# A change to a kernel

A Trainium2 kernel in raw Bass. Each change is traced through the code before it is run; then its result is given, and at the end why.

## The inputs

The reference program's inputs, by name, type and shape:

~~~text
x: float32 [4, 512, 128]
ctx_1024: float32 [4, 77, 128]
mask_BxSxS2_ff1: float32 [4, 512, 77]
mask_BxS2_bf0: bool [4, 77]
mask_BxS2_bf1: bool [4, 77]
g_xattn: float32 [4]
g_ffn: float32 [4]
L0_xattn_Wq: float32 [128, 128]
L0_xattn_bq: float32 [128]
L0_xattn_Wk: float32 [128, 128]
L0_xattn_bk: float32 [128]
L0_xattn_Wv: float32 [128, 128]
L0_xattn_bv: float32 [128]
L0_ffn_W_fc: float32 [512, 128]
L0_ffn_ln_w: float32 [512]
L0_ffn_ln_b: float32 [512]
L0_ffn_W_proj: float32 [128, 512]
L1_xattn_Wq: float32 [128, 128]
L1_xattn_bq: float32 [128]
L1_xattn_Wk: float32 [128, 128]
L1_xattn_bk: float32 [128]
L1_xattn_Wv: float32 [128, 128]
L1_xattn_bv: float32 [128]
L1_xattn_Wo: float32 [128, 128]
L1_xattn_bo: float32 [128]
L1_xattn_logit_scale: float32 [16]
L1_xattn_bias_table: float32 [257, 16]
L1_ffn_gate_w: float32 [128, 64]
L1_ffn_gate_b: float32 [64]
L1_ffn_w1: float32 [64, 128, 512]
L1_ffn_b1: float32 [64, 512]
L1_ffn_w2: float32 [64, 512, 128]
L1_ffn_b2: float32 [64, 128]
L2_xattn_ln_x_g: float32 [128]
L2_xattn_ln_x_b: float32 [128]
L2_xattn_ln_l_g: float32 [128]
L2_xattn_ln_l_b: float32 [128]
L2_xattn_qn_g: float32 [64]
L2_xattn_kn_g: float32 [64]
L2_xattn_Wq: float32 [128, 1024]
L2_xattn_Wkv: float32 [128, 2048]
L2_xattn_Wout: float32 [1024, 128]
L2_xattn_bout: float32 [128]
L2_ffn_router_w: float32 [128, 8]
L2_ffn_w1: float32 [8, 128, 352]
L2_ffn_v1: float32 [8, 128, 352]
L2_ffn_w2: float32 [8, 352, 128]
L2_ffn_bias: float32 [128]
L3_xattn_Wq: float32 [128, 128]
L3_xattn_Wk: float32 [128, 128]
L3_xattn_Wv: float32 [128, 128]
L3_xattn_Wo: float32 [128, 128]
L3_xattn_q_norm_w: float32 [8]
L3_xattn_k_norm_w: float32 [8]
L3_ffn_Wg: float32 [16, 128]
L3_ffn_We_gate: float32 [16, 64, 128]
L3_ffn_We_up: float32 [16, 64, 128]
L3_ffn_We_down: float32 [16, 128, 64]
L3_ffn_Ws_gate: float32 [256, 128]
L3_ffn_Ws_up: float32 [256, 128]
L3_ffn_Ws_down: float32 [128, 256]
L3_ffn_Wsg: float32 [1, 128]
~~~

## The kernel

This version passes the check below. Parts that the changes do not touch are left out, as marked.

~~~python
from contextlib import ExitStack, contextmanager
import concourse.bass as bass
import numpy as np
from concourse import mybir
F32 = mybir.dt.float32
BF16 = mybir.dt.bfloat16
I32 = mybir.dt.int32
U32 = mybir.dt.uint32
ALU = mybir.AluOpType
ACT = mybir.ActivationFunctionType
AX = mybir.AxisListType
B, S, D = 4, 512, 128
# ... lines 13 to 17 left out
H, DH = 16, 8
# ... lines 19 to 91 left out
def layer_norm(c, name, pieces, loads=None, scratch=None, eps=LN_EPS):
# ... lines 93 to 95 left out
    with ExitStack() as ctx, c.phase():
# ... lines 97 to 101 left out
        centred, squared, var_ready, logged, rstd_ready, normed, shifted = (
            c.sem(f"{name}_{s}") for s in ("centred", "squared", "var_ready", "logged", "rstd_ready", "normed", "shifted"))
        with nc.Block() as block:
# ... lines 105 to 109 left out
            def _(pe):
# ... lines 111 to 115 left out
                for i, (src, _, w, _, _) in enumerate(pieces):
                    if i >= 4:
                        pe.wait_ge(normed, i - 3)
# ... lines 119 to 124 left out
            def _(act):
                def scale(i):
                    w, (factor, addend) = pieces[i][2:4]
                    act.wait_ge(var_ready, i + 1)
                    if i >= 2:
                        act.wait_ge(normed, i - 1)
                    nc.scalar.activation(lnv[:, i % 2, :w], var[:, i % 4, :w], ACT.Ln, bias=addend,
# ... lines 132 to 145 left out
            def _(dve):
                shifts = 0
                for i, (_, dst, w, _, affine) in enumerate(pieces):
                    dve.wait_ge(rstd_ready, i + 1)
                    if affine is None:
                        nc.vector.tensor_tensor(dst, cen[:, i % 4, :w], rstd[:, i % 2, :w],
                                                ALU.mult).then_inc(normed, 1)
# ... lines 153 to 156 left out
                    nc.vector.scalar_tensor_tensor(out=dst, in0=cen[:, i % 4, :w], scalar=gain, in1=rstd[:, i % 2, :w],
                                                   op0=ALU.mult, op1=ALU.mult).then_inc(normed, 1)
                    dve.wait_ge(normed, i + 1)
                    nc.vector.tensor_scalar(dst, dst, shift, None, ALU.add).then_inc(shifted, 1)
                    shifts += 1
                dve.wait_ge(normed, n)
# ... lines 163 to 175 left out
def ternary_ffn(c, name, gate, weights, more_loads):
# ... lines 177 to 181 left out
    with ExitStack() as ctx, c.phase():
# ... lines 183 to 195 left out
        sp_, sq_, ssum = sb("sp", [P, S]), sb("sqq", [P, S]), sb("ssum", [P, 2, S])
# ... lines 197 to 201 left out
        (centred, squared, var_ready, logged, rstd_ready, normed) = (
            sem(n) for n in ("centred", "squared", "var_ready", "logged", "rstd_ready", "normed"))
# ... lines 204 to 210 left out
        with nc.Block() as block:
# ... lines 212 to 215 left out
            def _(pe):
                def up(n):
# ... lines 218 to 220 left out
                    if j == 0:
                        pe.wait_ge(normed, b + 1)
# ... lines 223 to 282 left out
            def _(act):
                def scale(b):
                    act.wait_ge(var_ready, b + 1)
                    if b >= 2:
                        act.wait_ge(normed, b - 1)
                    nc.scalar.activation(lnv[:, b % 2, :], HP[:, b % 2, :], ACT.Ln, bias=LN_EPS).then_inc(logged, 1)
# ... lines 289 to 317 left out
                def root(i, j):
                    act.wait_ge(var_made, j)
                    nc.scalar.activation(lv[:, i:j, :], v[:, i:j, :], ACT.Ln, bias=LN_EPS).then_inc(v_log, 1)
# ... lines 321 to 327 left out
            def _(dve):
                def normal(b):
                    dve.wait_ge(rstd_ready, b + 1)
                    nc.vector.tensor_tensor(c.xn[:, tokens(b)], CY[:, b, :], rstd[:, b % 2, :],
                                            ALU.mult).then_inc(normed, 1)
# ... lines 333 to 523 left out
def sorted_glu_moe(c, name, gate, more_loads):
# ... lines 525 to 529 left out
    with ExitStack() as whole, c.phase():
# ... lines 531 to 537 left out
        with ExitStack() as ctx:
# ... lines 539 to 552 left out
            with ExitStack() as own:
# ... lines 554 to 586 left out
                (centred, squared, var_ready, logged, rstd_ready, normed) = (
                    sem(n) for n in ("centred", "squared", "var_ready", "logged", "rstd_ready", "normed"))
# ... lines 589 to 593 left out
                with nc.Block() as block:
# ... lines 595 to 607 left out
                    def _(pe):
# ... lines 609 to 614 left out
                        def route(b):
                            pe.wait_ge(normed, b + 1)
# ... lines 617 to 664 left out
                    def _(act):
# ... lines 666 to 670 left out
                        def scale(b):
                            act.wait_ge(var_ready, b + 1)
                            if b >= 2:
                                act.wait_ge(normed, b - 1)
                            nc.scalar.activation(lnv[:, b % 2, :], VAR[:, b % 2, :], ACT.Ln,
# ... lines 676 to 706 left out
                    def _(dve):
                        def normal(b):
                            dve.wait_ge(rstd_ready, b + 1)
                            nc.vector.tensor_tensor(c.xn[:, tokens(b)], CEN[:, b, :], rstd[:, b % 2, :],
                                                    ALU.mult).then_inc(normed, 1)
# ... lines 712 to 1051 left out
def shared_moe(c, name, gate, weights, out):
# ... lines 1053 to 1056 left out
    with ExitStack() as ctx, c.phase():
# ... lines 1058 to 1083 left out
        (centred, squared, var_ready, logged, rstd_ready, normed, pair_made) = (
            sem(n) for n in ("centred", "squared", "var_ready", "logged", "rstd_ready", "normed", "pair_made"))
# ... lines 1086 to 1100 left out
        with nc.Block() as block:
# ... lines 1102 to 1118 left out
            def _(pe):
# ... lines 1120 to 1125 left out
                def route(first, last, bank):
                    pe.wait_ge(normed, last)
# ... lines 1128 to 1168 left out
                for n in range(N):
                    b, u = divmod(n, U)
                    if n < 2:
                        pe.wait_ge(normed, 2 * n + 2)
# ... lines 1173 to 1204 left out
            def _(act):
                def scale(b):
                    act.wait_ge(var_ready, b + 1)
                    if b >= 2:
                        act.wait_ge(normed, b - 1)
                    nc.scalar.activation(lnv[:, b % 2, :], BP[:, b % 2, :], ACT.Ln, bias=LN_EPS).then_inc(logged, 1)
# ... lines 1211 to 1248 left out
            def _(dve):
                steps = 0
                def normal(b):
                    dve.wait_ge(rstd_ready, b + 1)
                    nc.vector.tensor_tensor(c.xn[:, tokens(b)], GU[:, b, :], rstd[:, b % 2, :],
                                            ALU.mult).then_inc(normed, 1)
# ... lines 1255 to 1318 left out
                def spread(n):
# ... lines 1320 to 1346 left out
                for n in range(N):
# ... lines 1348 to 1357 left out
                    spread(n)
# ... lines 1359 to 1397 left out
def capacity_moe(c, name, gate, ring):
# ... lines 1399 to 1402 left out
    with ExitStack() as whole, c.phase():
# ... lines 1404 to 1408 left out
        with ExitStack() as ctx:
# ... lines 1410 to 1421 left out
            with ExitStack() as own:
# ... lines 1423 to 1445 left out
                (centred, squared, var_ready, logged, rstd_ready, normed) = (
                    sem(n) for n in ("centred", "squared", "var_ready", "logged", "rstd_ready", "normed"))
# ... lines 1448 to 1456 left out
                with nc.Block() as block:
# ... lines 1458 to 1468 left out
                    def _(pe):
# ... lines 1470 to 1475 left out
                        def route(b):
                            pe.wait_ge(normed, b + 1)
# ... lines 1478 to 1540 left out
                    def _(act):
# ... lines 1542 to 1546 left out
                        def scale(b):
                            act.wait_ge(var_ready, b + 1)
                            if b >= 2:
                                act.wait_ge(normed, b - 1)
                            nc.scalar.activation(lnv[:, b % 2, :], VAR[:, b % 2, :], ACT.Ln,
# ... lines 1552 to 1592 left out
                    def _(dve):
                        def normal(b):
                            dve.wait_ge(rstd_ready, b + 1)
                            nc.vector.tensor_tensor(c.xn[:, tokens(b)], CEN[:, b, :], rstd[:, b % 2, :],
                                                    ALU.mult).then_inc(normed, 1)
# ... lines 1598 to 1889 left out
def latent_attention(c, name, gate):
    nc, d = c.nc, c.dram
    NP, HD, NK = 8, 64, 5
    R = B * NP
    RAW, HS = 3, S // 2
    with ExitStack() as ctx, c.phase():
# ... lines 1896 to 1902 left out
        Wq, Wk, Wv = (sb(n, [P, NP * P]) for n in ("Wq", "Wk", "Wv"))
        Wo = sb("Wo", [P, NP, P])
# ... lines 1905 to 1907 left out
        ones64 = sb("ones64", [P, HD])
# ... lines 1909 to 1914 left out
        knc, kncb = sb("knc", [P, NP, B * SK]), sb("kncb", [P, NP, B * SK], BF16)
        V = sb("V", [P, 2, QT, S])
        Vc = sb("Vc", [P, B, NP * P])
        sq, clip, lnn, rn = (sb(n, [P, 2, S]) for n in ("sq", "clip", "lnn", "rn"))
        rms_rows, den_rows = sb("rms_rows", [P, HS]), sb("den_rows", [P, HS])
# ... lines 1920 to 1925 left out
        lnd, rden = sb("lnd", [P, S]), sb("rden", [P, S])
        on = sb("on", [P, NP, S])
# ... lines 1928 to 1930 left out
        MS, QK = ps("MS", [P, 2, S]), ps("QK", [P, 2, S])
        DEN, O = MS[:, 0, :], MS[:, 1, :]
        QP, KP = QK[:, 0, :], QK[:, 1, :]
        turned, first_turned = DEN[:, 0:S // 2].bitcast(BF16), SP[:, 0, 0:S // 2].bitcast(BF16)
# ... lines 1935 to 1937 left out
        PIECES = [(c.xT[:, b * S:(b + 1) * S], c.xn[:, b * S:(b + 1) * S], S, twice, 2, TP[:, 0, :] if b == 0 else DEN,
# ... lines 1939 to 1944 left out
        def n_sq(i):
            return on[:, 2 + i % 2, :]
        def n_ln(i):
            return on[:, 4 + i % 2, :]
        def n_rs(i):
            return on[:, 6 + i % 2, :]
# ... lines 1951 to 1956 left out
        def roots_of(g):
            return on[:, 0:2, :] if g == 1 else rn[:, :, :]
# ... lines 1959 to 1962 left out
        (q_ready, k_ready, q_squared, k_squared, ms_ready, ms_clipped, ms_log, ms_rms, q_normed, k_normed, q_cast,
         k_cast) = (sem(n) for n in (
            "q_ready", "k_ready", "q_squared", "k_squared", "ms_ready", "ms_clipped", "ms_log", "ms_rms", "q_normed",
            "k_normed", "q_cast", "k_cast"))
        q_spread, k_spread, den_spread, o_kept = (sem(n) for n in ("q_spread", "k_spread", "den_spread", "o_kept"))
        (c_ready, c_squared, cs_ready, c_clipped, c_log, c_rms, c_normed, c_cast) = (sem(n) for n in (
            "c_ready", "c_squared", "cs_ready", "c_clipped", "c_log", "c_rms", "c_normed", "c_cast"))
        (v_ready, v_copied, s_ready, s_used, nm_made, nm_turned, negm_ready, t_ready, p_ready, added, summed, pv_done,
         den_made, den_log, den_ready, o_normed, y_ready, x_updated) = (sem(n) for n in (
            "v_ready", "v_copied", "s_ready", "s_used", "nm_made", "nm_turned", "negm_ready", "t_ready", "p_ready",
            "added", "summed", "pv_done", "den_made", "den_log", "den_ready", "o_normed", "y_ready", "x_updated"))
        FIRST_V = QT + 1
        def half(h):
            return slice(HD * h, HD * h + HD)
        def k_squares(g):
            return 2 * g + 2 if g < RAW else 2 * RAW + g - RAW + 1
        def width(k):
            return SK if k == 0 else P
        def keys_of(r, k):
            b, p = divmod(r, NP)
            if k == 0:
                return lambda h: knc[half(h), p, b * SK:(b + 1) * SK]
            return lambda h: kn[half(h), r % 4, (k - 1) * P:k * P]
        def values_of(r, k):
            b, p = divmod(r, NP)
            g = r // 4
            if k == 0:
                return lambda h: Vc[0:SK, b, p * P + HD * h:p * P + HD * h + HD]
            at = (p % 4) * P
            return lambda h: V[:, g % 2, k - 1, at + HD * h:at + HD * h + HD]
        def group(r):
            return r // 4 + 1
        def has_values(r):
            return 0 <= r and group(r) < R // 4
        def v_count(r):
            return min(r + 1, R - 4)
        with nc.Block() as block:
            @block.sync
            def _(sp):
                sp.dma_start(vec[:, :], d["A2_vec"]).then_inc(vec_in, 16)
                for dst, src in ((Wq, "A2_Wq"), (Wk, "A2_Wk")):
                    sp.dma_start(dst[:, :], d[src]).then_inc(qk_in, 16)
                sp.dma_start(rowm[0:SK, :], d["rowmask2"]).then_inc(masks_in, 16)
                sp.dma_start(keym[:, :], d["keymask2"].partition_broadcast(P)).then_inc(masks_in, 16)
# ... lines 2007 to 2034 stand in the diff
                    src, _, w, _, _, bank, _ = PIECES[i]
                    if i == 2:
                        pe.wait_ge(ms_clipped, 3)
                    if i >= 3:
                        pe.wait_ge(n_normed, i)
                    nc.tensor.matmul(bank[:, 0:w], c.center[:, :], src, start=True, stop=True).then_inc(n_centred, 1)
                def variance(i):
                    w, bank = PIECES[i][2], PIECES[i][6]
                    pe.wait_ge(n_squared, i + 1)
                    if i >= 3:
                        pe.wait_ge(n_logged, i)
                    nc.tensor.matmul(bank[:, 0:w], c.mean[:, :], n_sq(i)[:, 0:w], start=True,
                                     stop=True).then_inc(n_var, 1)
                def project(g):
                    b, p = divmod(g, NP)
# ... lines 2050 to 2052 left out
                    if g >= 3:
                        pe.wait_ge(k_normed, g)
# ... lines 2055 to 2058 left out
                def means(g):
# ... lines 2060 to 2062 left out
                    if g >= RAW:
                        for j in range(2):
                            for n in range(2):
                                at = 32 * (2 * j + n)
                                mm = nc.tensor.matmul(MS[at:at + 32, 0, 0:HS], blk[:, HD - 16:HD + 16],
                                                      mine[:, j, n * HS:(n + 1) * HS], start=True, stop=True)
                        mm.then_inc(ms_ready, 1)
                        return
                    for h in range(2):
                        nc.tensor.matmul(MS[half(h), 0, :], ones64[half(h), :], mine[half(h), 0, :], start=True,
                                         stop=True)
                        mm = nc.tensor.matmul(MS[half(1 - h), 1, :], ones64[half(h), :], mine[half(h), 1, :],
# ... lines 2075 to 2103 left out
                def first_values(i):
                    bank = (DEN, O, QP, KP, QP)[i]
                    if i == 0:
                        pe.wait_ge(v_in, 16)
                        pe.wait_ge(ms_clipped, 1)
# ... lines 2109 to 2119 left out
                def later_values(i):
                    b, j = divmod(i, 2)
                    pe.wait_ge(k_normed, i + 4)
                    nc.tensor.matmul(KP[0:SK, :], cn[:, b * SK:(b + 1) * SK], Wv[:, j * S:(j + 1) * S], start=True,
                                     stop=True).then_inc(later_ready, 1)
                def maxima(g, u):
                    b, p = divmod(g, NP)
# ... lines 2127 to 2135 left out
                    if u == QT and g < NP:
                        pe.wait_ge(c_cast, p // 2 + 1)
                    if u < QT:
                        for h in range(2):
                            mm = nc.tensor.matmul(SP[:, h, :], qnb[half(h), g % 4, u * P:(u + 1) * P],
                                                  knb[half(h), g % 4, :], start=True, stop=True)
                    else:
                        for h in range(2):
                            nc.tensor.matmul(SP[:, h, 0:QT * SK].rearrange("q (t k) -> q t k", t=QT),
                                             c.onesb[half(h), :],
                                             negQ[half(h), b:b + 1, :].broadcast_to([HD, QT, SK]),
                                             start=True, stop=False, skip_group_check=True)
                        for t in range(QT):
                            for h in range(2):
                                mm = nc.tensor.matmul(SP[:, h, t * SK:(t + 1) * SK],
                                                      qnb[half(h), g % 4, t * P:(t + 1) * P],
                                                      kncb[half(h), p, b * SK:(b + 1) * SK],
# ... lines 2153 to 2160 left out
                def scores(r, k):
                    n, keys = width(k), keys_of(r, k)
                    if k == 0 and r < NP:
# ... lines 2164 to 2166 left out
                    for h in range(2):
                        if r or k:
                            pe.wait_ge(p_ready, (r * NK + k - 1) * 2 + h + 1)
                        nc.tensor.matmul(TP[0:n, h, :], keys(h), qn[half(h), r % 4, :], start=True, stop=False)
                    if k == 0:
                        pe.wait_ge(negm_ready, r + 1)
                    for h in range(2):
                        nc.tensor.matmul(TP[0:n, h, :], c.onesb[half(h), 0:n], negm[half(h), r % 2, :],
                                         start=False, stop=True).then_inc(t_ready, 1)
                def values(r, k):
                    n, of = width(k), values_of(r, k)
                    if k == 0:
                        if r:
                            pe.wait_ge(o_kept, r)
                        if r >= 4:
                            pe.wait_ge(v_copied, v_count(r - r % 4 - 1))
                    pe.wait_ge(p_ready, (r * NK + k) * 2 + 2)
                    for h in range(2):
                        mm = nc.tensor.matmul(O[half(h), :], of(h), prob[0:n, 2 * k + h, :],
                                              start=k == 0, stop=k == NK - 1)
                    mm.then_inc(pv_done, 1)
                def sums(r):
                    pe.wait_ge(summed, 2 * r + 2)
                    for h in range(2):
                        if r == R - 1:
# ... lines 2192 to 2198 stand in the diff
                def make_values(r):
                    g, j = group(r), r % 4
                    b = g // 2
                    pe.wait_ge(q_normed, min(r + 4, R))
                    nc.tensor.matmul(QP[:, :], c.xn[:, b * S + j * P:b * S + (j + 1) * P],
                                     Wv[:, (g % 2) * S:(g % 2 + 1) * S], start=True, stop=True).then_inc(v_ready, 1)
                def output(b, bank, pairs):
                    if bank is O:
                        pe.wait_ge(o_kept, (b + 1) * NP)
                    for p in pairs:
                        pe.wait_ge(o_normed, b * NP + p + 1)
                        mm = nc.tensor.matmul(bank[:, :], Wo[:, p, :], on[:, p, :], start=p == 0, stop=p == NP - 1)
                    if p == NP - 1:
# ... lines 2212 to 2228 left out
                pe.wait_ge(q_normed, 1)
                pe.wait_ge(k_normed, 1)
# ... lines 2231 to 2236 left out
                pe.wait_ge(ms_clipped, 2)
# ... lines 2238 to 2256 left out
                for r in range(R):
                    b, p = divmod(r, NP)
                    for s in range(NK):
                        scores(r, s)
                        if s < NK - 1 and r + 1 < R:
                            maxima(r + 1, s + 1)
                        if s == NK - 1 and r + 2 < R:
                            maxima(r + 2, 0)
                        if s == 0 and r == 0:
                            variance(4)
                        if s == (0 if r else 1) and r + 3 < R:
                            if has_values(r - 1):
                                pe.wait_ge(v_copied, v_count(r - 1))
                            if r == 0:
                                pe.wait_ge(first_q, 2)
# ... lines 2272 to 2287 stand in the diff
                            else:
                                for k in range(3):
                                    values(r, k)
                        if s == 4:
                            if r + 1 < R:
                                if r:
                                    pe.wait_ge(den_log, r)
                                elif r + 3 < R:
                                    pe.wait_ge(ms_clipped, r + 4)
                                turn(r + 1)
                            if has_values(r):
                                make_values(r)
                            if 0 < r < 2 * B:
                                later_values(r)
                            if p == 0 and b:
                                pe.wait_ge(x_updated, b)
                                for k in range(3):
                                    values(r, k)
                values(R - 1, 3)
                values(R - 1, 4)
                sums(R - 1)
                pe.wait_ge(k_normed, R)
                output(B - 1, KP, range(NP))
            @block.scalar
            def _(act):
# ... lines 2313 to 2318 left out
                def scale_x(i):
# ... lines 2320 to 2323 left out
                    nc.scalar.activation(n_ln(i)[:, 0:w], bank[:, 0:w], ACT.Ln, bias=addend,
# ... lines 2325 to 2333 left out
                def square_k(g):
# ... lines 2335 to 2337 left out
                    if g >= RAW:
# ... lines 2339 to 2341 left out
                    for h in range(2):
                        nc.scalar.activation(squares_of(g)[half(1 - h), 1, :], raw_bank(g)[half(h), 1, :], ACT.Square)\
                            .then_inc(k_squared, 1)
                def rms(g):
                    act.wait_ge(ms_clipped, g + 1)
                    if g in (1, 2):
                        act.wait_ge(ms_rms, g)
                    if g >= RAW:
                        nc.scalar.activation(lnn[:, 0, 0:HS], clip[:, 0, 0:HS], ACT.Ln).then_inc(ms_log, 1)
                        act.wait_ge(ms_log, g + 1)
                        act.wait_ge(q_normed, g)
                        act.wait_ge(k_normed, g)
                        nc.scalar.activation(rms_rows[:, :], lnn[:, 0, 0:HS], ACT.Exp, scale=-0.5)\
                            .then_inc(ms_rms, 1)
                        return
                    nc.scalar.activation(lnn[:, :, :], clip[:, :, :], ACT.Ln).then_inc(ms_log, 1)
                    act.wait_ge(ms_log, g + 1)
                    if g == 2:
                        act.wait_ge(q_normed, 1)
                        act.wait_ge(k_normed, 1)
                    nc.scalar.activation(roots_of(g), lnn[:, :, :], ACT.Exp, scale=-0.5).then_inc(ms_rms, 1)
# ... lines 2363 to 2367 left out
                def rms_context(i):
# ... lines 2369 to 2371 left out
                    nc.scalar.activation(acc[:, :, 0:CW], c_clip(i), ACT.Ln).then_inc(c_log, 1)
# ... lines 2373 to 2384 left out
                def exponentials(r, k):
                    n, b = width(k), r // NP
# ... lines 2387 to 2393 left out
                                act.wait_ge(added, (r - 1) * 6 + (4, 2, 2, 6)[k])
                            else:
                                act.wait_ge(summed, 2 * r)
                        elif k in (1, 2):
                            act.wait_ge(cs_ready, 4)
                        elif k >= 3:
                            act.wait_ge(c_normed, 4)
                        nc.scalar.activation(prob[0:n, 2 * k + h, :], TP[0:n, h, :], ACT.Exp,
                                             bias=rowneg[0:n, b:b + 1] if k == 0 else 0.0).then_inc(p_ready, 1)
                def copy_values(r):
                    g, j = group(r), r % 4
                    act.wait_ge(v_ready, FIRST_V + r + 1)
# ... lines 2406 to 2416 stand in the diff
                    act.wait_ge(den_log, r + 1)
                    act.wait_ge(o_normed, r)
                    nc.scalar.activation(rden[:, :], lnd[:, :], ACT.Exp, scale=-1.0).then_inc(den_ready, 1)
                nc.scalar.preload_act_table_set(LOG_EXP)
                square_x(0)
                square_x(1)
                scale_x(0)
                scale_x(1)
                square_q(0)
                square_k(0)
                square_context(0)
                rms(0)
# ... lines 2429 to 2446 left out
                scale_x(3)
                rms_context(3)
                square_x(4)
                for r in range(R):
                    if r and has_values(r - 1):
                        copy_values(r - 1)
                    if 1 < r <= 2 * B:
                        keep_later(r - 1)
                    for k in range(NK):
                        exponentials(r, k)
                        if r == 0 and k == 0:
                            scale_x(4)
# ... lines 2459 to 2465 stand in the diff
                denominators(R - 1)
            @block.vector
            def _(dve):
                def clip_means(g):
# ... lines 2470 to 2475 stand in the diff
                        return
                    nc.vector.tensor_scalar(clip[:, :, :], MS[:, :, :], 1.0 / HD, 1e-16, ALU.mult,
# ... lines 2478 to 2491 stand in the diff
                                                   in1=rn[:, 1, :], op0=ALU.mult, op1=ALU.mult).then_inc(k_normed, 1)
                def clip_context(i):
                    dve.wait_ge(cs_ready, i + 1)
                    if i >= 2:
                        dve.wait_ge(c_normed, i - 1)
                    nc.vector.tensor_scalar(c_clip(i), context_bank(i)[:, :, 0:CW], 1.0 / HD, 1e-16, ALU.mult,
                                            ALU.max).then_inc(c_clipped, 1)
                def normal(i):
                    _, dst, w, _, at, bank, _ = PIECES[i]
                    dve.wait_ge(n_rooted, i + 1)
                    nc.vector.scalar_tensor_tensor(out=dst, in0=bank[:, 0:w], scalar=vec[:, at:at + 1],
                                                   in1=n_rs(i)[:, 0:w], op0=ALU.mult,
# ... lines 2504 to 2544 left out
                def combine(g):
# ... lines 2546 to 2548 left out
                    nc.vector.tensor_tensor(nm[:, :, 0:P:HD], lat[:, g % 2, :].rearrange("q (t h) -> q t h", h=2),
# ... lines 2550 to 2559 left out
                def keep_output(r):
                    dve.wait_ge(pv_done, (r + 1) * NK)
                    if r >= NP:
                        dve.wait_ge(y_ready, r // NP)
                    nc.vector.tensor_copy(on[:, r % NP, :], O[:, :]).then_inc(o_kept, 1)
                def normalise(r):
                    dve.wait_ge(den_ready, r + 1)
                    if r >= NP:
                        dve.wait_ge(y_ready, r // NP)
                    nc.vector.tensor_tensor(on[:, r % NP, :], O[:, :], rden[:, :], ALU.mult).then_inc(o_normed, 1)
# ... lines 2570 to 2575 left out
                nc.vector.memset(ones64[:, :], 1.0).then_inc(prep, 1)
                dve.wait_ge(vec_in, 16)
                nc.vector.tensor_scalar(cv[:, 0:1], vec[:, 4:5], HD ** -0.5, None, ALU.mult).then_inc(prep, 1)
# ... lines 2579 to 2583 left out
                nc.vector.tensor_scalar(negQ[:, :, :], keym[:, :].rearrange("p (b k) -> p b k", b=B), -NEG / HD,
                                        NEG / HD, ALU.mult, ALU.add).then_inc(prep, 1)
                nc.vector.tensor_scalar(rowneg[0:SK, :], rowm[0:SK, :], -NEG, NEG, ALU.mult, ALU.add).then_inc(prep, 1)
                keep_context(0)
                clip_means(0)
# ... lines 2589 to 2595 left out
                clip_means(1)
# ... lines 2597 to 2599 left out
                clip_means(2)
# ... lines 2601 to 2607 left out
                keep_context(3)
                normal(2)
                reduce(1, 0)
                clip_context(2)
                copy_first_values(4)
                clip_context(3)
                normal(3)
                for r in range(R):
                    b, p = divmod(r, NP)
                    if r + 1 < R:
                        reduce(r + 1, 1)
                    if r == 0:
# ... lines 2620 to 2633 stand in the diff
                    if r + 3 < R:
                        norm_q(r + 3)
                        norm_k(r + 3)
                    if p == 0 and b:
                        dve.wait_ge(prep, 7)
                        update(b - 1, O)
                    if r + 2 < R:
                        reduce(r + 2, 0)
                    if r + 1 < R:
                        shift(r + 1)
                    add_last(r)
                normalise(R - 1)
                update(B - 1, KP)
                dve.wait_ge(x_updated, B)
            @block.gpsimd
            def _(pool):
                def cast_q(g):
                    pool.wait_ge(q_normed, g + 1)
                    nc.gpsimd.tensor_copy(qnb[:, g % 4, :], qn[:, g % 4, :]).then_inc(q_cast, 1)
                def cast_k(g):
                    pool.wait_ge(k_normed, g + 1)
                    nc.gpsimd.tensor_copy(knb[:, g % 4, :], kn[:, g % 4, :]).then_inc(k_cast, 1)
# ... lines 2656 to 2661 stand in the diff
                        if r:
                            pool.wait_ge(den_made, r)
                        nc.gpsimd.tensor_tensor(acc[:, h, :], prob[:, 2 + h, :], prob[:, 4 + h, :],
                                                ALU.add).then_inc(added, 1)
                    for h in range(2):
# ... lines 2667 to 2672 stand in the diff
                        nc.gpsimd.tensor_tensor(acc[:, h, :], acc[:, h, :], prob[:, 6 + h, :],
                                                ALU.add).then_inc(added, 1)
                def root_raw(g):
                    pool.wait_ge(ms_rms, g + 1)
                    pool.wait_ge(raw_kept, 2 * g)
                    nc.gpsimd.tensor_tensor(qn[:, g, :], qn[:, g, :], roots_of(g)[:, 0, :], ALU.mult)\
                        .then_inc(q_normed, 1)
                    nc.gpsimd.tensor_tensor(kn[:, g, :], kn[:, g, :], roots_of(g)[:, 1, :], ALU.mult)\
                        .then_inc(k_normed, 1)
                def root_context(i):
                    pool.wait_ge(c_rms, i + 1)
                    pool.wait_ge(c_kept, i + 1)
# ... lines 2685 to 2689 left out
                root_raw(1)
                cast_q(1)
                cast_k(1)
                root_raw(2)
                cast_q(2)
                cast_k(2)
                root_context(1)
                cast_context(1)
                root_context(2)
                cast_context(2)
                root_context(3)
                cast_context(3)
# ... lines 2702 to 2716 stand in the diff
                pool.wait_ge(added, 6 * R)
class QuadTables:
    def __init__(self, c, ctx, name, wq, wk, wv, wo=None, mask=False, relbias=False, rope=False):
        self.c = c
        nc, d = c.nc, c.dram
        def sb(n, shape, dt=F32):
            return ctx.enter_context(nc.sbuf_tensor(f"{name}_{n}", shape, dt))
        self.Wq, self.Wk, self.Wv = sb("Wq", [P, P]), sb("Wk", [P, P]), sb("Wv", [P, P])
        self.vec = sb("vec", [P, 8])
        self.first = [(self.Wk[:, :], d[wk]), (self.vec[:, :], d[name + "_vec"])]
        self.loads = [(self.Wq[:, :], d[wq]), (self.Wv[:, :], d[wv])]
        if wo:
# ... lines 2729 to 2767 left out
def quad_attention(c, name, gate, tables, bv=False, wo=False, mask=False, relbias=False, rope=False,
                   more_loads=None):
    nc, d = c.nc, c.dram
    with ExitStack() as ctx, c.phase():
# ... lines 2772 to 2791 left out
        lnd, rden, osb, on, up = (sb(n, [P, S]) for n in ("lnd", "rden", "osb", "on", "up"))
# ... lines 2793 to 2812 left out
        TP, A, OD = ps("TP", [P, QUAD, 512]), ps("A", [P, 2, 512]), ps("OD", [P, 2, 512])
        O, DEN = OD[:, 0, :], OD[:, 1, :]
        turned = A[:, 0, 0:S // 2].bitcast(BF16)
        sq, lnv, rstd = prob[:, 0:2, :], prob[:, 2:4, :], prob[:, 4:6, :]
        (centred, squared, var_ready, logged, rstd_ready, normed) = (
            sem(n) for n in ("centred", "squared", "var_ready", "logged", "rstd_ready", "normed"))
        (k_ready, k_sq, k_ms, k_log, k_made, q_ready, q_sq, q_ms, q_log, q_rms, q_parts, q_added, q_made, q_cast,
         v_ready, v_made, consts, exp_scale, kb_made, masked, k_step, k_spread, tall_made) = (sem(n) for n in (
            "k_ready", "k_sq", "k_ms", "k_log", "k_made", "q_ready", "q_sq", "q_ms", "q_log", "q_rms", "q_parts",
            "q_added", "q_made", "q_cast", "v_ready", "v_made", "consts", "exp_scale", "kb_made", "masked", "k_step",
            "k_spread", "tall_made"))
        (s_ready, s_used, nm_turned, negm_ready, t_ready, t_added, p_ready, pv_done, den_log, den_ready, o_copied,
         o_normed, y_ready, up_ready, x_updated) = (sem(n) for n in (
            "s_ready", "s_used", "nm_turned", "negm_ready", "t_ready", "t_added", "p_ready", "pv_done", "den_log",
            "den_ready", "o_copied", "o_normed", "y_ready", "up_ready", "x_updated"))
# ... lines 2828 to 2833 left out
        with nc.Block() as block:
# ... lines 2835 to 2843 left out
            def _(pe):
                def maxima(b, u):
                    t, half = u // 2, u % 2
                    bank = OD if b == 0 and half else A
# ... lines 2848 to 2856 left out
                    if b == 0 and half == 0 and relbias and t < 3:
# ... lines 2858 to 2864 left out
                    for j in range(2):
                        g = 2 * half + j
# ... lines 2867 to 2874 left out
                    for j in range(2):
                        g = 2 * half + j
# ... lines 2877 to 2902 left out
                def values(n):
                    b, i = divmod(n, CH)
                    r = rows_of(i)
                    if i == 0 and b:
                        pe.wait_ge(o_copied, b)
                    pe.wait_ge(p_ready, 2 * (n + 1))
                    if rope and n == 0:
                        pe.wait_ge(v_spread, 4)
                    for g in range(QUAD):
                        nc.tensor.matmul(O[quarter(g), :], vexp[0:r, b, i * P + 32 * g:i * P + 32 * g + 32],
                                         prob[0:r, 4 * (n % 2) + g, :], start=i == 0, stop=i == CH - 1)
                def sums(n):
                    b, i = divmod(n, CH)
                    r = rows_of(i)
                    if i == 0 and b:
                        pe.wait_ge(up_ready if wo else den_log, b)
                    for g in range(QUAD):
                        mm = nc.tensor.matmul(DEN[quarter(g), :], c.rowmask[0:r, i, :],
                                              prob[0:r, 4 * (n % 2) + g, :], start=i == 0, stop=i == CH - 1)
                    mm.then_inc(pv_done, 1)
                def output(b):
                    pe.wait_ge(den_log, b + 1)
                    pe.wait_ge(o_normed, b + 1)
                    nc.tensor.matmul(DEN[:, :], Wo[:, :], on[:, :], start=True, stop=True).then_inc(y_ready, 1)
# ... lines 2927 to 2936 left out
                def queries(b):
                    tokens = c.xn[:, b * S:(b + 1) * S]
                    pe.wait_ge(normed, b + 1)
# ... lines 2940 to 2972 left out
                if rope:
                    nc.tensor.matmul(A[:, 1, 0:KV], Wkp[:, :], ctxall, start=True, stop=True).then_inc(k_ready, 1)
                    pe.wait_ge(k_sq, 1)
                    nc.tensor.matmul(TP[:, 3, 0:KV], blk8[:, :], lnd[:, 0:KV], start=True, stop=True).then_inc(k_ms, 1)
# ... lines 2977 to 3022 left out
                for n in range(N):
# ... lines 3024 to 3028 left out
                    if n:
                        values(n - 1)
# ... lines 3031 to 3034 left out
                    if n:
                        sums(n - 1)
# ... lines 3037 to 3040 left out
                values(N - 1)
                sums(N - 1)
# ... lines 3043 to 3045 left out
            def _(act):
# ... lines 3047 to 3058 left out
                def denominators(b):
                    act.wait_ge(pv_done, CH * b + CH)
                    nc.scalar.activation(lnd[:, :], DEN[:, :], ACT.Ln).then_inc(den_log, 1)
                    act.wait_ge(den_log, b + 1)
                    if b:
                        act.wait_ge(o_normed, b)
                    nc.scalar.activation(rden[:, :], lnd[:, :], ACT.Exp, scale=-1.0).then_inc(den_ready, 1)
                    if b < B - 1:
                        nc.scalar.copy(osb[:, :], O[:, :]).then_inc(o_copied, 1)
                def raise_by(b):
                    act.wait_ge(y_ready if wo else o_normed, b + 1)
                    if b:
                        act.wait_ge(x_updated, b)
                    nc.scalar.activation(up[:, :], DEN[:, :] if wo else on[:, :], ACT.Identity, bias=cv[:, 2:3],
# ... lines 3073 to 3078 left out
                def scale_x(b):
                    act.wait_ge(var_ready, b + 1)
                    if b >= 2:
                        act.wait_ge(normed, b - 1)
                    nc.scalar.activation(lnv[:, b % 2, :], OD[:, b % 2, :], ACT.Ln, bias=LN_EPS).then_inc(logged, 1)
# ... lines 3084 to 3092 left out
                if rope:
# ... lines 3094 to 3098 left out
                    def rms(b):
                        act.wait_ge(q_ms, b + 1)
                        nc.scalar.activation(rln[:, b % 2, :], OD[:, b % 2, :], ACT.Ln,
# ... lines 3102 to 3111 left out
                    nc.scalar.activation(lnd[:, 0:KV], A[:, 0, 0:KV], ACT.Square).then_inc(k_sq, 1)
                    square_x(1)
                    act.wait_ge(k_ms, 1)
                    nc.scalar.activation(rden[:, 0:KV], TP[:, 3, 0:KV], ACT.Ln, bias=1e-6,
# ... lines 3116 to 3118 left out
                    nc.scalar.activation(osb[:, 0:KV], rden[:, 0:KV], ACT.Exp, scale=-0.5).then_inc(k_log, 1)
# ... lines 3120 to 3167 left out
            def _(dve):
                def reduce(b, u):
                    t, half = u // 2, u % 2
# ... lines 3171 to 3173 left out
                    nc.vector.tensor_reduce(
                        nm[:, t, 64 * half:64 * half + 64].rearrange("p (a x) -> p a x", a=2)[:, :, 0:HQ],
                        (OD if b == 0 and half else A)[:, :, 0:ROWS].rearrange("p a (h k) -> p a h k", h=HQ),
# ... lines 3177 to 3198 left out
                def normal(b):
                    dve.wait_ge(rstd_ready, b + 1)
                    nc.vector.tensor_tensor(c.xn[:, b * S:(b + 1) * S], TP[:, b, :], rstd[:, b % 2, :],
                                            ALU.mult).then_inc(normed, 1)
# ... lines 3203 to 3224 left out
                elif rope:
                    dve.wait_ge(k_ready, 2)
                    dve.wait_ge(k_sq, 1)
                    nc.vector.scalar_tensor_tensor(out=on[:, 0:KV], in0=A[:, 0, 0:KV], scalar=vec[:, 4:5],
# ... lines 3229 to 3232 left out
                    nc.vector.tensor_tensor(prob[:, 6, 0:KV], on[:, 0:KV], up[:, 0:KV],
# ... lines 3234 to 3240 left out
                def spread_keys():
                    if rope:
                        dve.wait_ge(k_step, 2)
                    nc.vector.tensor_tensor(
# ... lines 3245 to 3247 left out
                        ALU.mult).then_inc(k_spread, 1)
                    dve.wait_ge(k_spread, 1)
# ... lines 3250 to 3335 left out
                dve.wait_ge(den_ready, B)
                dve.wait_ge(up_ready, B - 1)
                nc.vector.tensor_tensor(on[:, :], O[:, :], rden[:, :], ALU.mult).then_inc(o_normed, 1)
# ... lines 3339 to 3342 left out
            def _(pool):
# ... lines 3344 to 3372 left out
                for b in range(B - 1):
                    pool.wait_ge(den_ready, b + 1)
                    pool.wait_ge(o_copied, b + 1)
                    nc.gpsimd.tensor_tensor(on[:, :], osb[:, :], rden[:, :], ALU.mult).then_inc(o_normed, 1)
# ... lines 3377 to 3402 left out
def shape_constants():
# ... lines 3404 to 3417 left out
    def rope(n, theta):
        freqs = f(theta) ** (-np.arange(0, DH, 2, dtype=f) / f(DH))
        ang = np.arange(n, dtype=f)[:, None] * freqs[None]
        half = d % DH % (DH // 2)
        sign = np.where(d % DH < DH // 2, -1.0, 1.0).astype(f)
        return np.cos(ang)[:, half].T.astype(f), (np.sin(ang)[:, half].T * sign[:, None]).astype(f)
# ... lines 3424 to 3433 left out
def layout(i):
# ... lines 3435 to 3447 left out
    half = DH // 2
    partner = np.arange(P) // DH * DH + (np.arange(P) % DH + half) % DH
# ... lines 3450 to 3529 left out
~~~

## The check

Each version is built for the chip and then run in the instruction-level simulator with its race detector on. The run must end, and the outputs must be finite and agree with the reference within bounds. A version can fail by a data race, a semaphore race, a deadlock, NaN or inf, wrong values, a read of memory that it has not written, or a refusal by the build. The simulator fills memory that was never written with NaN and refuses most reads of bytes that still belong to an earlier tile. The race detector takes semaphore waits and drains, with what follows from them, as order. Queue order serves between TensorE's matmuls and transposes, except in the row-tile case below; on another engine it does not order a compute instruction's write after an earlier compute instruction's read, whatever the distance. It also counts as data races, when nothing orders them, two engines on one PSUM bank and 32-partition quadrant, reads included; two matmuls from different row tiles of one tiling mode into one bank and quadrant; and two Pool instructions in which different Q7 cores both read or both write the same 16 partitions, the cores being counted from each operand's start partition. A wait on an engine's compute instruction covers its earlier compute instructions. Most reads of SBUF or PSUM bytes last written under another tensor's name are refused, padding included.

## Change 1, to the kernel above

~~~diff
--- before.py
+++ after.py
@@ -2007,28 +2007,31 @@
                 sp.dma_start(blk[:, :], d["blk64"]).then_inc(blk_in, 16)
                 sp.dma_start(Wv[:, :], d["A2_Wv"]).then_inc(v_in, 16)
                 sp.dma_start(Wo[:, :, :], d["A2_Wo"]).then_inc(o_in, 16)
+                def spread_roots(g, j, normed, spread):
+                    sp.wait_ge(ms_rms, g + 1)
+                    sp.wait_ge(normed, g)
+                    for n in range(2):
+                        at = 32 * (2 * j + n)
+                        sp.dma_start(rn[:, j, n * HS:(n + 1) * HS],
+                                     rms_rows[at:at + 32, :].rearrange("i (c t) -> i c t", c=1)
+                                     .broadcast_to([32, 4, HS])).then_inc(spread, 16)
+                def spread_denominators(r):
+                    sp.wait_ge(den_ready, r + 1)
+                    if r:
+                        sp.wait_ge(o_normed, r)
+                    for n in range(2):
+                        sp.dma_start(rden[:, n * HS:(n + 1) * HS],
+                                     den_rows[HD * n:HD * n + HD, :].rearrange("i (c t) -> i c t", c=1)
+                                     .broadcast_to([HD, 2, HS])).then_inc(den_spread, 16)
                 for r in range(R):
-                    g = r + RAW
-                    if g < R:
-                        sp.wait_ge(ms_rms, g + 1)
-                        for j, normed, spread in ((0, q_normed, q_spread), (1, k_normed, k_spread)):
-                            sp.wait_ge(normed, g)
-                            for n in range(2):
-                                for h in range(2):
-                                    at = 32 * (2 * j + n) + 16 * h
-                                    sp.dma_start(rn[half(h), j, n * HS:(n + 1) * HS],
-                                                 rms_rows[at:at + 16, :].rearrange("i (c t) -> i c t", c=1)
-                                                 .broadcast_to([16, 4, HS])).then_inc(spread, 16)
-                    if r:
-                        sp.wait_ge(den_ready, r)
-                        if r >= 2:
-                            sp.wait_ge(o_normed, r - 1)
-                        for h in range(2):
-                            for n in range(2):
-                                at = 32 * (2 * h + n)
-                                sp.dma_start(rden[half(h), n * HS:(n + 1) * HS],
-                                             den_rows[at:at + 32, :].rearrange("i (c t) -> i c t", c=1)
-                                             .broadcast_to([32, 2, HS])).then_inc(den_spread, 16)
+                    if r + RAW < R:
+                        spread_roots(r + RAW, 0, q_normed, q_spread)
+                    if r >= 2 * B:
+                        spread_denominators(r - 1)
+                    if r + RAW < R:
+                        spread_roots(r + RAW, 1, k_normed, k_spread)
+                    if 0 < r < 2 * B:
+                        spread_denominators(r - 1)
             @block.tensor
             def _(pe):
                 def centre(i):
@@ -2192,7 +2195,7 @@
                             mm = nc.tensor.matmul(DEN[half(h), :], ones64[:, :], acc[:, h, :], start=True, stop=True)
                             continue
                         for n in range(2):
-                            at = 32 * (2 * h + n)
+                            at = 32 * (2 * n + h)
                             mm = nc.tensor.matmul(DEN[at:at + 32, 0:HS], ones64[:, 0:32],
                                                   acc[:, h, n * HS:(n + 1) * HS], start=True, stop=True)
                     mm.then_inc(den_made, 1)
@@ -2272,16 +2275,14 @@
                             project(r + 3)
                         if s == 1 and r:
                             values(r - 1, 3)
-                        if s == (1 if r else 2):
+                            values(r - 1, 4)
+                        if s == 2:
                             if r == 0:
                                 pe.wait_ge(n_shifted, B + 1)
                             if r + 3 < R:
                                 means(r + 3)
-                        if s == 2 and r:
-                            values(r - 1, 4)
-                            if r + 3 < R:
-                                pe.wait_ge(ms_clipped, r + 4)
-                            sums(r - 1)
+                            if r:
+                                sums(r - 1)
                         if s == 3:
                             if p == 0 and b:
                                 output(b - 1, O, range(NP))
@@ -2406,11 +2407,13 @@
                     nc.scalar.copy(V[:, g % 2, j, :], QP[:, :]).then_inc(v_copied, 1)
                 def denominators(r):
                     act.wait_ge(den_made, r + 1)
+                    if r + 4 < R:
+                        act.wait_ge(ms_clipped, r + 5)
                     if r < R - 1:
                         nc.scalar.activation(lnd[:, 0:HS], DEN[:, 0:HS], ACT.Ln).then_inc(den_log, 1)
                         act.wait_ge(den_log, r + 1)
                         if r:
-                            act.wait_ge(den_spread, 64 * r)
+                            act.wait_ge(den_spread, 32 * r)
                         nc.scalar.activation(den_rows[:, :], lnd[:, 0:HS], ACT.Exp, scale=-1.0).then_inc(den_ready, 1)
                         return
                     nc.scalar.activation(lnd[:, :], DEN[:, :], ACT.Ln).then_inc(den_log, 1)
@@ -2459,7 +2462,7 @@
                         if k == (0 if r else 1) and r + 3 < R:
                             square_q(r + 3)
                             square_k(r + 3)
-                        if k == (1 if r else 3) and r + 3 < R:
+                        if k == (2 if r else 3) and r + 3 < R:
                             rms(r + 3)
                         if k == 2 and r:
                             denominators(r - 1)
@@ -2470,6 +2473,8 @@
                     dve.wait_ge(ms_ready, g + 1)
                     if g:
                         dve.wait_ge(ms_log, g)
+                    if g > RAW:
+                        dve.wait_ge(den_made, g - RAW)
                     if g >= RAW:
                         nc.vector.tensor_scalar(clip[:, 0, 0:HS], MS[:, 0, 0:HS], 1.0 / HD, 1e-16, ALU.mult,
                                                 ALU.max).then_inc(ms_clipped, 1)
@@ -2478,14 +2483,14 @@
                                             ALU.max).then_inc(ms_clipped, 1)
                 def norm_q(g):
                     if g >= RAW:
-                        dve.wait_ge(q_spread, 64 * (g - RAW + 1))
+                        dve.wait_ge(q_spread, 32 * (g - RAW + 1))
                     else:
                         dve.wait_ge(ms_rms, g + 1)
                     nc.vector.scalar_tensor_tensor(out=qn[:, g % 4, :], in0=QP[:, :], scalar=cv[:, 0:1],
                                                    in1=rn[:, 0, :], op0=ALU.mult, op1=ALU.mult).then_inc(q_normed, 1)
                 def norm_k(g):
                     if g >= RAW:
-                        dve.wait_ge(k_spread, 64 * (g - RAW + 1))
+                        dve.wait_ge(k_spread, 32 * (g - RAW + 1))
                     else:
                         dve.wait_ge(ms_rms, g + 1)
                     nc.vector.scalar_tensor_tensor(out=kn[:, g % 4, :], in0=KP[:, :], scalar=vec[:, 5:6],
@@ -2620,14 +2625,12 @@
                         normal(4)
                     if r + 1 < R:
                         reduce(r + 1, 2)
-                    if 0 < r < R - 3:
-                        clip_means(r + 3)
+                    if r:
+                        keep_output(r - 1)
                     if r + 1 < R:
                         reduce(r + 1, 3)
-                    if r == 0:
+                    if r + 3 < R:
                         clip_means(r + 3)
-                    if r:
-                        keep_output(r - 1)
                     if r + 1 < R:
                         reduce(r + 1, 4)
                         combine(r + 1)
@@ -2656,6 +2659,11 @@
                 def cast_context(i):
                     pool.wait_ge(c_normed, i + 1)
                     nc.gpsimd.tensor_copy(kncb[:, 2 * i:2 * i + 2, :], knc[:, 2 * i:2 * i + 2, :]).then_inc(c_cast, 1)
+                def divide(r):
+                    pool.wait_ge(o_kept, r + 1)
+                    pool.wait_ge(den_spread, 32 * (r + 1))
+                    nc.gpsimd.tensor_tensor(on[:, r % NP, :], on[:, r % NP, :], rden[:, :],
+                                            ALU.mult).then_inc(o_normed, 1)
                 def add_chunks(r):
                     for h in range(2):
                         pool.wait_ge(p_ready, r * 2 * NK + 5 + h)
@@ -2667,6 +2675,8 @@
                         pool.wait_ge(added, r * 6 + h + 1)
                         nc.gpsimd.tensor_tensor(acc[0:SK, h, :], acc[0:SK, h, :], prob[0:SK, h, :],
                                                 ALU.add).then_inc(added, 1)
+                    if r:
+                        divide(r - 1)
                     for h in range(2):
                         pool.wait_ge(p_ready, r * 2 * NK + 7 + h)
                         pool.wait_ge(added, r * 6 + h + 3)
@@ -2702,15 +2712,8 @@
                 pool.wait_ge(prep, 4)
                 pool.wait_ge(n_centred, B + 1)
                 nc.gpsimd.tensor_scalar(c.xT[:, :], c.xT[:, :], cv[:, 1:2], None, ALU.add).then_inc(prep, 1)
-                def divide(r):
-                    pool.wait_ge(o_kept, r + 1)
-                    pool.wait_ge(den_spread, 64 * (r + 1))
-                    nc.gpsimd.tensor_tensor(on[:, r % NP, :], on[:, r % NP, :], rden[:, :],
-                                            ALU.mult).then_inc(o_normed, 1)
                 for r in range(R):
                     add_chunks(r)
-                    if r:
-                        divide(r - 1)
                     if r + 3 < R:
                         cast_q(r + 3)
                         cast_k(r + 3)
~~~

### Trace

1. The diff, in order.
- SP: `spread_roots` issues 2 DMAs per j into `rn[:, j, ...]`, down from 4. `spread_denominators` issues 2 into `rden`, and the loop order changes.
- PE `sums`: the row offset becomes `32 * (2 * n + h)` in `DEN`.
- PE loop: `values(r-1, 4)` moves to s=1. `means(r+3)` moves to s=2, directly followed by `sums(r-1)`. The wait `ms_clipped, r + 4` between them is removed.
- ACT `denominators`: a new wait on `ms_clipped, r + 5`, and `den_spread` counts in 32s.
- ACT loop: `rms(r+3)` moves to k=2.
- DVE `clip_means`: a new wait `den_made, g - RAW` for g > 3.
- DVE `norm_q`/`norm_k`: thresholds in 32s.
- DVE loop: `keep_output(r-1)` moves before reduce 3, `clip_means(r+3)` after it.
- Pool: `divide(r-1)` moves inside `add_chunks(r)`, with its threshold in 32s.

2. Root spreading. Does one DMA of 32 rows, each repeated 4 times, match the two old ones? The destination partition is 4i + c. Rows i = 0..15 go to partitions 0..63 and 16..31 to 64..127, which is what `half(h)` with `at + 16 * h` gave. For j=1, n=1, `at` = 96 and the rows end at 128. Both sides hold 128*256 elements. The repeated dim is on the source, which the Trainium skill's DMA page permits, and the destination names each element once. The mapping is the same.

3. Denominator spreading. `sums` puts (n=0,h=0) at 0, (0,1) at 32, (1,0) at 64 and (1,1) at 96. The DMA for n reads `den_rows[64n:64n+64]` with each row repeated twice, so h=0 rows go to partitions 0..63 and h=1 rows to 64..127. `rden[:, n*HS:...]` therefore holds what it should.

4. Semaphore counts. Each spread now adds 2*16 = 32. `norm_q(3)` waits for 32 and `norm_q(4)` for 64. `divide(0)` waits for 32, and `denominators(1)` waits for 32*1 before overwriting `den_rows`. Can increments of a later spread meet an earlier wait? `spread_roots(4, 0)` first waits for `q_normed` 4, which follows `norm_q(3)`. `spread_denominators(1)` waits for `o_normed` 1, after `divide(0)` consumed its 32. The counts stay separate.

5. Could the new waits form a cycle? At r=1, PE s=1 issues `values(0,3)` and `values(0,4)`, needing `p_ready` 8 and 10 from round 0. At s=2, `means(4)` needs squares that ACT makes at k=1. `sums(0)` needs `summed` 2, from round 0. DVE runs reduce(2,2), `keep_output(0)` with `pv_done` 5, reduce(2,3), whose maxima PE issues at s=2 before `means`, then `clip_means(4)`. That last needs `ms_ready` 5, `ms_log` 4 and `den_made` 1. ACT at k=2 runs `rms(4)` on `ms_clipped` 5, then `denominators(0)` on `den_made` 1 and `ms_clipped` 5. PE needs none of these before `sums(0)`, so the chain advances.

6. SP and Pool in the same round. `spread_roots(4, 0)` needs `ms_rms` 5 and `q_normed` 4, both reachable, then j=1 and `spread_denominators(0)` on `den_ready` 1. Pool's `add_chunks(1)` reaches `divide(0)` after its k=2 waits (`p_ready` 15 and 16), which precede `denominators(0)` on ACT. From r=8 the denominator DMA sits between the two root DMAs; `den_ready` r needs no k spread of that round. At r=28, `clip_means(31)` waits for `den_made` 28, given by `sums(27)`, and `denominators(27)` waits for `ms_clipped` 32. At r=29, `denominators(28)` skips the wait because 28+4 is not below 32. No cycle shows in the printed lines; the bodies of `turn`, `shift` and `add_last` are left out.

7. What now protects the means between their write and the clip? `means(4)` writes `MS[at:at+32, 0, 0:HS]` for `at` = 0, 32, 64, 96, thus all 128 partitions, bank 0, columns 0..255. `DEN, O = MS[:, 0, :], MS[:, 1, :]` makes `DEN` the same bank 0. `sums(0)` writes `DEN[at:at+32, 0:HS]` with the same four values of `at` and `start=True, stop=True`: the same partitions and the same 1024 bytes. By the PSUM page of the Trainium skill, a first matmul overwrites and does not add. The old code kept `pe.wait_ge(ms_clipped, r + 4)` between the two; the new code has only the `summed` wait inside `sums`.

8. Could DVE still clip in time? The added `dve.wait_ge(den_made, g - RAW)` for g=4 waits for `den_made` 1, incremented by the last matmul of `sums(0)`. PE issues that after `means(4)`, and matmuls complete in program order. So `MS[:, 0, 0:HS]` always holds the denominators of r=0 when `clip_means(4)` reads it. The means of g=4 are gone on every schedule. The same happens for g = 5..31, with `sums(g-4)`; g=3 escapes because round 0 issues no `sums`.

9. Is it reported as a race? The two matmul sets both use all 128 contraction rows (`blk[:, ...]`, `ones64[:, 0:32]`), so they share one row tile and TensorE queue order serves. The DVE read follows `den_made`. ACT's read of `DEN` follows `ms_clipped` 5. PE's next write there, `turn(2)`, waits for `den_log` 1, which lies behind that clip. Bank 0 is therefore ordered throughout, and the bytes are merely the wrong ones. They were written under the tensor name `MS`, so no stale-name read arises either.

10. Effect. `clip` becomes den/64 where the mean square of q or k belonged. `rms_rows` is its power -0.5, spread to `rn`, and `norm_q(4)`/`norm_k(4)` scale by it. The rows also mix roles: row group 32..63 means j=0, n=1 in one layout and h=1, n=0 in the other. Softmax denominators are positive and the clip floors at 1e-16, so Ln and Exp stay finite. The maxima are computed from the same wrongly scaled q and k, so the exponents are still shifted by their own maximum. The scores of 28 of the 32 head pairs have a wrong temperature per token.

11. Remaining moves. `keep_output(r-1)` waits for `pv_done` 5r, now given at s=1, and `values(r, 0)` waits for `o_kept` r. `divide` waits for `o_kept` and the full `den_spread`. `rden` is rewritten only after `o_normed`. `rms(r+3)` keeps its waits on `q_normed` and `k_normed` before overwriting `rms_rows`. These hold.

12. Weighing. The certain fault is `sums(r-1)` overwriting the means of g=r+3 before the clip, from r=1 on, with the DVE wait enforcing the wrong order. It is fully synchronised and finite, so wrong values are expected. A race or hang in the unprinted bodies is a smaller possibility, as is an overflow from badly scaled scores.

Verdict before the run: it gives wrong values (chance of passing: 4 in 100).

### Result

The version produced NaN or inf.

~~~text
NonfiniteError: dt.float32@a2_TP_set:[[1024, 128], [1, 512]]_acted has 25 nonfinite elements, 0.03814697265625%
~~~

## Trying a fix

Steps 7 and 8 found the fault, and step 12 the overflow: the 25 nonfinite elements come from `a2_TP_set` through ACT, likely `ACT.Exp` in `exponentials`. `sums(r - 1)` needs columns of `DEN` apart from the means; `HS:S` is free and keeps the wait removed.

~~~diff
--- before.py
+++ after.py
@@ -2197,5 +2197,5 @@
                         for n in range(2):
                             at = 32 * (2 * n + h)
-                            mm = nc.tensor.matmul(DEN[at:at + 32, 0:HS], ones64[:, 0:32],
+                            mm = nc.tensor.matmul(DEN[at:at + 32, HS:S], ones64[:, 0:32],
                                                   acc[:, h, n * HS:(n + 1) * HS], start=True, stop=True)
                     mm.then_inc(den_made, 1)
@@ -2411,5 +2411,5 @@
                         act.wait_ge(ms_clipped, r + 5)
                     if r < R - 1:
-                        nc.scalar.activation(lnd[:, 0:HS], DEN[:, 0:HS], ACT.Ln).then_inc(den_log, 1)
+                        nc.scalar.activation(lnd[:, 0:HS], DEN[:, HS:S], ACT.Ln).then_inc(den_log, 1)
                         act.wait_ge(den_log, r + 1)
                         if r:
~~~

Means stay in columns 0..255 and denominators take 256..511 of one bank. A first matmul clears bits, not the means' data. `den_made` orders both writes before the clip, `ms_clipped` orders the clip before ACT's read, and `den_log` orders that read before `turn`. No count or space total changes. The remaining risk is a fault in a left-out body that the nonfinite values hid, such as a bank race or a missing wait. Chance of passing: 88 in 100.

The patched version passed the check.

The run confirms the two-line patch; on a chip it was not run. It cures the fault: means and sums no longer share bytes, and no `ms_clipped` wait returns between them on PE. No part of the change is given up. "denominators take 256..511" holds only up to r = 30: `sums(R - 1)` still writes all of `DEN`, with no means left to lose. "Means stay in columns 0..255" holds only from g = 3: the earlier means use whole rows of `MS` and are clipped before the first `sums`. That `HS:S` is free rests partly on left-out lines, such as the body of `turn`; the printed `turned` takes only columns 0..255. How the nonfinite values arose was not tested.

## Why change 1 failed

By the Trainium skill's PSUM page, a matmul with `start=True` overwrites its output and, elsewhere in the bank on the quadrants it writes, clears bits but not data. Queue order makes two such writes from one row tile legal, but where their bytes overlap the first result must be read before the second write. Before the change, `pe.wait_ge(ms_clipped, r + 4)` let the clip read the means first. The overwrite follows TensorE program order, so a chip would compute from the same wrong means; whether it reaches inf there is not run.

The trace in hindsight. Steps 7 and 8 found the overwrite. Step 10 went wrong on the symptom: "the exponents are still shifted by their own maximum". The shift was assumed exact. The printed lines show different operands: `maxima` multiplies `qnb` and `knb`, filled by `cast_q` and `cast_k`, while `scores` uses `qn` and `kn` with `negm` added. The declarations of `qnb`, `knb` and `negm` are left out; the printed `kncb` and `turned` are BF16. With the normalisation lost, the scores can grow, and a bf16 relative error can become a large absolute one under Exp; this is the likely path to the overflow. Step 10 settled finiteness only for the Ln and Exp of `clip`, and step 12 then ranked overflow below wrong values.

Step 5 also misplaces the squares: by `k == (0 if r else 1)`, ACT makes those of g=4 at k=0 in round 1, not at k=1. That is earlier, so its finding of no cycle is unaffected.

The trace named no second definite fault, and the passing run of the patched version showed none.

To carry over. When a change removes the wait between two writers of one PSUM region, check whether they write the same bytes and whether the second write can come before the first result is read. If a normaliser is lost, compare the precision of the maximum with that of the score under Exp before forecasting finite values.
